# A change to a kernel

A Trainium2 kernel in raw Bass. Each change is traced through the code before it is run; then its result is given, and at the end why.

## The inputs

From the reference program:

~~~python
kernel_name = 'mk_xattn_ffn_d1_seqx_r4_51124d'
_drawn_inputs = setup_inputs
def setup_inputs(seed: int=0):
    np.random.seed(seed)
    _w = jnp.asarray
    def _rec_inputs():
        import jax
        import jax.numpy as jnp
        _rk = jax.random.key(seed)
        x = 7.22e-05 + 1 * jax.random.normal(jax.random.fold_in(_rk, 1), (2, 1024, 256), jnp.float32)
        _lenS = 1024 - jax.random.randint(jax.random.fold_in(_rk, 7), (2,), 0, max(1, 1024 // 4) + 1, jnp.int32)
        _lenS2 = 77 - jax.random.randint(jax.random.fold_in(_rk, 8), (2,), 0, max(1, 77 // 4) + 1, jnp.int32)
        _ctx_1024P = jax.random.normal(jax.random.fold_in(_rk, 11), (2, 16, 256), jnp.float32)
        _ctx_1024c = jax.random.dirichlet(jax.random.fold_in(_rk, 511), 0.3 * jnp.ones((16,), jnp.float32), (2, 77))
        _ctx_1024t = jnp.einsum('bsk,bkd->bsd', _ctx_1024c, _ctx_1024P)
        _ctx_1024t = _ctx_1024t * jax.lax.rsqrt(jnp.mean(jnp.square(_ctx_1024t)) + 1e-12) * 0.953939
        ctx_1024 = 4.13588e-05 + 0.999923 * (_ctx_1024t + 0.3 * jax.random.normal(jax.random.fold_in(_rk, 611), (2, 77, 256), jnp.float32))
        return (x, ctx_1024)
    x, ctx_1024 = _rec_inputs()
    def _L0_xattn_setup():
        import jax, jax.numpy as jnp
        import numpy as np
        N_HEAD = 16
        key = jax.random.key(seed)
        ks = jax.random.split(key, 5)
        b, l, d = (4, 512, 256)
        dh = d // N_HEAD
        return {'q': jax.random.normal(ks[0], (b, l, d), dtype=jnp.float32), 'kv': jax.random.normal(ks[1], (b, l, d), dtype=jnp.float32), 'Wq': jax.random.normal(ks[2], (d, d), dtype=jnp.float32) * 0.02, 'Wkv': jax.random.normal(ks[3], (2 * dh, d), dtype=jnp.float32) * 0.02, 'Wc': jax.random.normal(ks[4], (d, d), dtype=jnp.float32) * 0.02}
    _L0_xattn_all = _L0_xattn_setup()
    _L0_xattn_in = {k: v for k, v in _L0_xattn_all.items() if k in ('Wq', 'Wkv', 'Wc')}
    del _L0_xattn_all
    def _L0_ffn_setup():
        import jax, jax.numpy as jnp
        import numpy as np
        HIDDEN = 256
        INTER = 512
        NUM_EXPERTS = 8
        TOPK = 2
        STD = 0.02
        key = jax.random.key(seed)
        k1, k2, k3, k4 = jax.random.split(key, 4)
        return {'hidden_states': jax.random.normal(k1, (1, 512, HIDDEN), dtype=jnp.float32), 'w1': jax.random.normal(k2, (NUM_EXPERTS, 2 * INTER, HIDDEN), dtype=jnp.float32) * STD, 'w2': jax.random.normal(k3, (NUM_EXPERTS, HIDDEN, INTER), dtype=jnp.float32) * STD, 'router_w': jax.random.normal(k4, (NUM_EXPERTS, HIDDEN), dtype=jnp.float32) * STD}
    _L0_ffn_all = _L0_ffn_setup()
    _L0_ffn_in = {k: v for k, v in _L0_ffn_all.items() if k in ('w1', 'w2', 'router_w')}
    del _L0_ffn_all
    return {'x': x, 'ctx_1024': ctx_1024, 'L0_xattn_Wq': _L0_xattn_in['Wq'], 'L0_xattn_Wkv': _L0_xattn_in['Wkv'], 'L0_xattn_Wc': _L0_xattn_in['Wc'], 'L0_ffn_w1': _L0_ffn_in['w1'], 'L0_ffn_w2': _L0_ffn_in['w2'], 'L0_ffn_router_w': _L0_ffn_in['router_w']}
def setup_inputs(seed=0):
    import zlib
    import numpy as np
    out = dict(_drawn_inputs(seed))
    spreads = {}
    factors = {'L0_xattn_Wq': 8.0, 'L0_ffn_w1': 8.0, 'L0_ffn_w2': 8.0, 'L0_ffn_router_w': 8.0}
    for name, (base, spread) in spreads.items():
        noise = np.random.default_rng([zlib.crc32(name.encode()), seed]).standard_normal(out[name].shape)
        drawn = base * np.exp(spread * noise) if base else spread * noise
        out[name] = jnp.asarray(drawn.astype(out[name].dtype))
    for name, factor in factors.items():
        out[name] = (out[name] * factor).astype(out[name].dtype)
    return out
~~~

## The kernel

This version passes the check below. Parts that the changes do not touch are left out, as marked.

~~~python
import math
from contextlib import ExitStack
import concourse.bass as bass
from concourse import mybir
F32 = mybir.dt.float32
F32R = mybir.dt.float32r
F16 = mybir.dt.float16
BF16 = mybir.dt.bfloat16
I32 = mybir.dt.int32
U32 = mybir.dt.uint32
ALU = mybir.AluOpType
ACT = mybir.ActivationFunctionType
AX = mybir.AxisListType
ds = bass.ds
P = 128
D = 256
DC = D // P
B = 2
S = 1024
T = B * S // P
HT = 4
QW = HT * P
NH = T // HT
# ... lines 24 to 29 stand in the diff
SX = NK + 8
RW = D + 8
E = 8
FI = 512
FC = FI // P
BLK = 2 * S * B // P + E - 1
GR = 4
EARLY = 2 * 2 * QW // P - E + 1
LATE = BLK - EARLY
# ... lines 39 to 43 left out
EC = WC1 + WC2
NC = E * EC
# ... lines 46 to 49 left out
assert DH ** -0.5 == SCALE and NC % LR == 0 and T * E == P
STEPS = 4
SLOTS = 2 * STEPS
# ... lines 53 to 75 stand in the diff
    lows = nc.dram_tensor("lows", [NC, P, CW], BF16).ap()
    with ExitStack() as ctx:
        def sb(name, shape, dt=F32):
            return ctx.enter_context(nc.sbuf_tensor(name, shape, dt))
        def sem(name):
            return ctx.enter_context(nc.semaphore(name))
        ps = ctx.enter_context(nc.psum_tensor("ps", [P, 8, 512], F32))
# ... lines 83 to 96 left out
        ident = sb("ident", [P, P])
        tri = sb("tri", [P, P], BF16)
        ones = sb("ones", [P, P], BF16)
        sel = sb("sel", [P, H], F32R)
        slot4 = sb("slot4", [P, HT])
        X = sb("X", [P, T, D])
# ... lines 103 to 110 left out
        vc = sb("vc", [NK, B, 32])
# ... lines 112 to 129 left out
        pT = sb("pT", [P, 8, QW])
        uT = sb("uT", [P, 2, QW])
# ... lines 132 to 142 left out
        ef = sb("ef", [P, 2, HT])
        o12 = sb("o12", [P, 2, HT, E])
        pr = sb("pr", [P, 2, HT, E])
        cnt = sb("cnt", [P, HT, E], BF16)
        csum = sb("csum", [P, E])
        runs = sb("runs", [P, NH + 1, E], BF16)
        lm = sb("lm", [P, HT, E])
# ... lines 150 to 160 stand in the diff
        end = sb("end", [P, E])
        full = sb("full", [P, E])
        used = sb("used", [P, E])
        du = sb("du", [P, E])
        pickb = sb("pickb", [P, BLK], F16)
        eb = sb("eb", [P, BLK], I32)
        idx = sb("idx", [P, BLK], U32)
# ... lines 168 to 193 left out
        ebf, first, colb, tokp, idf = (scratch(LATE) for _ in range(5))
        ce = scratch(E * T).rearrange("p (e t) -> p e t", t=T)
# ... lines 196 to 224 left out
        consts = sem("consts")
# ... lines 226 to 259 left out
        ex_ok = sem("ex_ok")
        pv_mm = sem("pv_mm")
        ut_ok = sem("ut_ok")
        tu_mm = sem("tu_mm")
        rd_ok = sem("rd_ok")
        on_ok = sem("on_ok")
        o_tr = sem("o_tr")
        oT_ok = sem("oT_ok")
        wc_mm = sem("wc_mm")
        x2_ok = sem("x2_ok")
        g2_ok = sem("g2_ok")
# ... lines 271 to 286 left out
        run_ok = sem("run_ok")
        pre_mm = sem("pre_mm")
        sl_ok = sem("sl_ok")
        hot_ok = sem("hot_ok")
        tab_mm = sem("tab_mm")
        tab_ok = sem("tab_ok")
        tot_mm = sem("tot_mm")
# ... lines 294 to 296 left out
        idx_mm = sem("idx_mm")
        idx_ok = sem("idx_ok")
# ... lines 299 to 312 left out
        ob_ok = sem("ob_ok")
# ... lines 314 to 316 left out
        def _(sp):
# ... lines 318 to 351 left out
            def outer_lows(g):
                sp.wait_ge(pv_mm, NH * STEPS - 1 + g)
# ... lines 354 to 357 left out
            at = [0]
            def keep_until(stop):
                keep_lows(at[0], stop)
                at[0] = stop
# ... lines 362 to 371 left out
            keep_until(high_before(2, 7))
            keep_residual(1)
# ... lines 374 to 383 stand in the diff
            outer_lows(1)
            keep_residual(2)
# ... lines 386 to 389 left out
        def _(pool):
# ... lines 391 to 412 left out
            def splits(start, stop):
                for n in range(start, stop):
                    pool.wait_ge(hi_ok, n + 1)
                    if n >= LR:
                        pool.wait_ge(low_out[n % LR], 16 * (n // LR))
                    for h in range(2):
                        part = slice(2 * h * P, 2 * (h + 1) * P)
                        op = pool.tensor_tensor(low[:, n % LR, part], raw[:, n + 2, part], W[:, n, part].bitcast(F32),
                                                ALU.subtract)
                    op.then_inc(low_ok, 1)
            def deviations(v):
                pool.wait_ge(v2_ok, v + 1)
                pool.tensor_tensor(rs2[:], rs2[:], half[:], ALU.pow).then_inc(rs2_ok, 1)
                pool.tensor_scalar(nm2[:], mv2[:, :, 0], -1.0, None, ALU.mult).then_inc(ng2_ok, 1)
                pool.wait_ge(rs2_ok, v + 1)
                pool.wait_ge(ng2_ok, v + 1)
                pool.tensor_tensor(nm2[:], nm2[:], rs2[:], ALU.mult).then_inc(nm2_ok, 1)
            splits(0, high_before(1, 6))
# ... lines 431 to 437 stand in the diff
                pool.indirect_dma_start(out=xg[:, b % GR, :], out_offset=None,
                                        in_=rows[0:2 * QW, :] if b < EARLY else rows, in_offset=at_rows(b)
                                        ).then_inc(g_in[b % GR], 16)
            pool.wait_ge(idx_ok, 1)
            pool.wait_ge(xn2_ok, 2 * HT)
            pool.wait_ge(x2_out, 16 * 2)
            pool.wait_ge(rows_out, 16 * (2 + 2))
# ... lines 445 to 472 stand in the diff
            act.dma_start(CT, ctxT.rearrange("(c p) n -> p c n", p=P)).then_inc(gt_in, 16)
            act.dma_start(WQ, Wq.rearrange("(c p) n -> p c n", p=P)).then_inc(gt_in, 16)
# ... lines 475 to 491 left out
            act.copy(vv[:], ps[0:NK, 1, 160:160 + B * DH].rearrange("p (b n) -> p b n", b=B)).then_inc(kv_out, 1)
            highs = [0]
            def high(count):
                for _ in range(count):
                    n = highs[0]
                    if n >= NC:
                        return
                    highs[0] += 1
                    if n >= 2:
                        act.wait_ge(low_ok, n - 1)
                    if n % EC == 0:
                        act.wait_ge(raw_in[n // EC], 16)
                    act.copy(W[:, n, :], raw[:, n + 2, :]).then_inc(hi_ok, 1)
# ... lines 505 to 508 left out
            def q_high(u, j):
                act.wait_ge(q_mm, 2 * u + j + 1)
                act.copy(qh[:, u, j, :], ps[:, 4 + j, :]).then_inc(qh_ok, 1)
            def maxima_turned(u):
                act.wait_ge(mx_tr, u + 1)
                act.copy(mT[:], ps[:, 5, :]).then_inc(mT_ok, 1)
            def exps(u, s):
# ... lines 516 to 519 left out
                act.activation(pT[0:NK, 4 * (n % 2):4 * (n % 2) + 4, :], ps[0:NK, 0:4, :], ACT.Exp).then_inc(ex_ok, 1)
            def sums_out(u, s):
                n = u * STEPS + s
# ... lines 523 to 529 stand in the diff
            def weights(v):
                act.wait_ge(lm_ok, v + 1)
# ... lines 532 to 540 left out
            act.copy(WC[:, :, D:RW], ps[:, 2, 16:16 + DC * E].rearrange("p (c e) -> p c e", c=DC)).then_inc(wr_out, 1)
# ... lines 542 to 556 left out
            def x2_normal(v, tiles):
                act.wait_ge(nm2_ok, v + 1)
                act.wait_ge(rows_out, 32 + 16 * v)
                for i in tiles:
                    act.activation(xn2[:, i, :], X[:, v * HT + i, :], ACT.Identity, bias=nm2[:, i:i + 1],
                                   scale=rs2[:, i:i + 1]).then_inc(xn2_ok, 1)
            for u in range(NH - 1):
                for k in range(SLOTS):
# ... lines 565 to 572 left out
                    if u == 2 and k == 1:
                        weights(0)
# ... lines 575 to 593 stand in the diff
            sums_out(3, 3)
            heads_turned(3, 0)
            heads_turned(3, 1)
            def rows_in(b):
                act.wait_ge(gx_tr, b + 1)
                act.copy(x_hi, ps[:, 2, 0:D]).then_inc(xh_ok, 1)
                act.wait_ge(xh_ok, b + 1)
                act.copy(x_b, x_hi.bitcast(F32)).then_inc(xb_ok, 1)
            def result(b, j, first):
# ... lines 603 to 606 left out
                act.activation(ob[:, j, :], ps[:, 4, 0:D], ACT.Copy, scale=xg[:, j, ds(e + D, 1)]).then_inc(ob_ok, 1)
            def step(i, first, last):
                for j in range(GR if not last else BLK - i * GR):
                    b = i * GR + j
                    act.wait_ge(h_mm, b + 1)
                    act.activation(sg, ps[:, 0, :], ACT.Silu).then_inc(sg_ok, 1)
                    if not (last and b == BLK - 1):
                        rows_in(b + 1)
                    if not (first and j == 0):
                        result(b - 1, (j - 1) % GR, first)
                    act.wait_ge(y_tr, b + 1)
# ... lines 618 to 628 stand in the diff
                if i == EARLY // GR:
                    act.wait_ge(eb_ok, 2)
# ... lines 631 to 636 left out
        def _(dve):
            dve.wait_ge(iotas, 5)
            dve.tensor_scalar(ident[:], iota_f[:], iota_p[:, 0:1], None, ALU.is_equal).then_inc(consts, 1)
            dve.memset(ones_f, 1.0).then_inc(consts, 1)
            dve.memset(ones[:], 1.0).then_inc(consts, 1)
            dve.tensor_scalar(tri[:], iota_f[:], iota_p[:, 0:1], None, ALU.is_gt).then_inc(consts, 1)
            dve.tensor_scalar(row_i[:], iota_i[:], 31, None, ALU.bitwise_and).then_inc(consts, 1)
            dve.tensor_scalar(iota_i[:], iota_i[:], 4, 3, ALU.logical_shift_right, ALU.bitwise_and).then_inc(consts, 1)
            dve.wait_ge(consts, 6)
            dve.tensor_tensor(sel[:], row_i[:], iota_f[:, 0:H], ALU.is_equal).then_inc(consts, 1)
            dve.tensor_tensor(slot4[:], iota_i[:, 0:HT], iota_f[:, 0:HT], ALU.is_equal).then_inc(consts, 1)
            def moments(u):
                here = slice(u * HT, (u + 1) * HT)
                dve.wait_ge(x_in[u], 16)
                for t in range(u * HT, (u + 1) * HT):
                    dve.bn_stats(st[:, t, :], X[:, t, :]).then_inc(ln_st, 1)
# ... lines 653 to 703 left out
            def spread(b):
                counted, k1, kx, kp = mask_rows(b)
                dve.tensor_tensor(kb[:, b, 0], kp.unsqueeze(1).broadcast_to([P, HT, NK]),
                                  slot4[:].unsqueeze(2).broadcast_to([P, HT, NK]), ALU.mult).then_inc(kb_ok, 1)
                dve.tensor_scalar(vc[:, b, 0:DH], vv[:, b, :], cc[:, b:b + 1], None, ALU.mult).then_inc(kb_ok, 1)
                dve.tensor_copy(vc[:, b, DH:DH + 1], cc[:, b:b + 1]).then_inc(kb_ok, 1)
# ... lines 710 to 713 left out
            def maxima(u, k):
                t, j = divmod(k, 2)
                at = logit_bank(u * SLOTS + k)
                dve.wait_ge(l1_mm, u * SLOTS + k + 1)
                if u >= 2 and k == 0:
                    dve.wait_ge(mx_tr, u - 1)
                dve.tensor_reduce(mx[:, t, u % 2, j * 8:j * 8 + 8].rearrange("p (r h) -> p r h", r=2),
                                  ps[:, at:at + 2, 0:HT * NK].rearrange("p r (h n) -> p r h n", n=NK),
                                  AX.X, ALU.max, negate=True).then_inc(mx_ok, 1)
            def normalise(u, s):
                n = u * STEPS + s
                j, o = divmod(s, 2)
# ... lines 726 to 732 stand in the diff
                                  uv[:, :, :, 0:DH], rden[:].unsqueeze(3).broadcast_to([P, HT, 4, DH]), ALU.mult
                                  ).then_inc(on_ok, 1)
            def residual(v, i):
# ... lines 736 to 739 left out
                dve.tensor_tensor(X[:, q, :], X[:, q, :], ps[:, WC_AT[v][i], 0:D], ALU.add).then_inc(x2_ok, 1)
                dve.tensor_tensor(g2[:, i, :], ps[:, WC_AT[v][i], D:RW], x0[:, q, :], ALU.add).then_inc(g2_ok, 1)
                dve.wait_ge(x2_ok, q + 1)
                dve.bn_stats(st2[:, i, :], X[:, q, :]).then_inc(st2_ok, 1)
                dve.wait_ge(g2_ok, q + 1)
# ... lines 745 to 750 left out
            def choose(v):
# ... lines 752 to 754 left out
                dve.tensor_scalar(rs2[:], mv2[:, :, 1], EPS, None, ALU.add).then_inc(v2_ok, 1)
                dve.wait_ge(top, TOPS * v + 2 * HT)
                dve.tensor_copy(ef[:], j8[:, :, 0:2].rearrange("p t k -> p k t")).then_inc(top, 1)
# ... lines 758 to 765 left out
                dve.tensor_tensor(cnt[:], o12[:, 0], o12[:, 1], ALU.add).then_inc(cnt_s, 1)
                dve.wait_ge(cnt_s, v + 1)
                dve.tensor_reduce(csum[:], cnt[:].rearrange("p t e -> p e t"), AX.X, ALU.add).then_inc(run_ok, 1)
                dve.wait_ge(run_ok, 2 * v + 1)
                dve.tensor_tensor(runs[:, v + 1, :], runs[:, v, :], csum[:], ALU.add).then_inc(run_ok, 1)
            def scaled(v):
                wide = lambda a: a.unsqueeze(2).broadcast_to([P, HT, E])
                dve.wait_ge(rs2_ok, v + 1)
                dve.tensor_tensor(lm[:], g2[:], v8[:, :, 0:1].broadcast_to([P, HT, E]), ALU.subtract).then_inc(weigh, 1)
                dve.wait_ge(weigh, 4 * v + 1)
                dve.tensor_tensor(lm[:], lm[:], wide(rs2[:]), ALU.mult).then_inc(lm_ok, 1)
            def weighed(v):
                wide = lambda a: a.unsqueeze(2).broadcast_to([P, HT, E])
                dve.wait_ge(exr_ok, v + 1)
                dve.tensor_reduce(sme[:], ex[:], AX.X, ALU.add).then_inc(weigh, 1)
                dve.wait_ge(weigh, 4 * v + 2)
                dve.reciprocal(sme[:], sme[:]).then_inc(weigh, 1)
                dve.tensor_tensor(ex[:], ex[:], cnt[:], ALU.mult).then_inc(weigh, 1)
                dve.wait_ge(weigh, 4 * v + 4)
                dve.wait_ge(rows_out, 32 + 16 * v)
                dve.tensor_tensor(xr[:, :, D:RW], ex[:], wide(sme[:]), ALU.mult).then_inc(rows_ok, 1)
            LINKS = 6
# ... lines 788 to 810 stand in the diff
                columns(v)
            def hots(v, start, stop):
                for n in range(start, stop):
                    i = n % HT
                    dve.tensor_scalar(bval[:, n, :], iota_h[:, :, 0:HC], colf[:, n:n + 1], tok_f[:, v * HT + i:v * HT + i + 1],
                                      ALU.is_equal, ALU.mult).then_inc(hot_ok, 1)
                    dve.tensor_scalar(asel[:, n, :], iota_h[:, :, 0:HC], rmf[:, n:n + 1], None, ALU.is_equal).then_inc(hot_ok, 1)
            def table(v):
                dve.wait_ge(tab_mm, v + 1)
                if v == 0:
                    dve.tensor_copy(tab[:], ps[:, TABLE_AT[v], 320:320 + P]).then_inc(tab_ok, 1)
                else:
                    dve.wait_ge(tab_ok, v)
                    dve.tensor_tensor(tab[:], ps[:, TABLE_AT[v], 320:320 + P], tab[:], ALU.add).then_inc(tab_ok, 1)
            moments(0)
            dve.wait_ge(kv_in, 16)
            dve.tensor_copy(WKR.rearrange("p c (s w) -> p c s w", w=DH),
                            WKV[:, :, 0:DH].unsqueeze(2).broadcast_to([P, DC, P // DH, DH])).then_inc(kv_rep, 1)
# ... lines 829 to 831 left out
            dve.scalar_tensor_tensor(RT[:], ps[:, 2, 0:E].unsqueeze(1).broadcast_to([P, DC, E]), -1.0 / D, RT[:],
                                     ALU.mult, ALU.add).then_inc(rt_ok, 1)
            dve.wait_ge(rt_ok, 1)
            for b in range(B):
                dve.tensor_copy(GT[:, :, b, NK:SX], RT[:]).then_inc(gx_ok, 1)
            moments(2)
# ... lines 838 to 849 stand in the diff
            picks(0)
# ... lines 851 to 870 left out
            def link(ins):
                planned[0] += 1
                ins.then_inc(plan, 1)
                dve.wait_ge(plan, planned[0])
            def wide_e(a, n):
                return a.unsqueeze(1).broadcast_to([P, n, E])
            def find_blocks(ends, n):
                link(dve.tensor_tensor(ebc[:, 0:n], blk_f[:, 0:n].unsqueeze(2).broadcast_to([P, n, E]), wide_e(ends[:], n),
                                       ALU.is_ge))
                link(dve.tensor_reduce(ebf[:, 0:n], ebc[:, 0:n], AX.X, ALU.add))
            def early_blocks():
# ... lines 882 to 888 stand in the diff
                link(dve.tensor_reduce(end[:], cum[:], AX.X, ALU.add))
                find_blocks(end, EARLY)
                dve.tensor_scalar(eb[:, 0:EARLY], ebf[:, 0:EARLY], float(E - 1), None, ALU.min).then_inc(eb_ok, 1)
            def early_columns():
                link(dve.tensor_tensor(ebn[:, 0:EARLY], ebc[:, 0:EARLY], wide_e(full[:], EARLY), ALU.mult))
                link(dve.tensor_reduce(first[:, 0:EARLY], ebn[:, 0:EARLY], AX.X, ALU.add))
                link(dve.tensor_tensor(first[:, 0:EARLY], blk_f[:, 0:EARLY], first[:, 0:EARLY], ALU.subtract))
                link(dve.scalar_tensor_tensor(colb[:, 0:EARLY], ebf[:, 0:EARLY], float(T), first[:, 0:EARLY],
                                              ALU.mult, ALU.add))
# ... lines 898 to 904 stand in the diff
                link(dve.tensor_tensor(used[:], used[:], full[:], ALU.min))
# ... lines 906 to 912 stand in the diff
            def late_ends():
                link(dve.tensor_tensor(cum[:], lt8[:], wide_e(nb[:], E), ALU.mult))
                link(dve.tensor_reduce(end[:], cum[:], AX.X, ALU.add))
                link(dve.tensor_tensor(nb[:], du[:], nb[:], ALU.subtract))
# ... lines 917 to 922 stand in the diff
                link(dve.scalar_tensor_tensor(first, first, used[:, 0:1], blk_f[:, 0:LATE], ALU.add, ALU.add))
                link(dve.scalar_tensor_tensor(colb, ebf, float(T), first, ALU.mult, ALU.add))
                dve.tensor_scalar(pickb[:, EARLY:BLK], colb, iota_p[:, 0:1], None, ALU.is_equal).then_inc(pickb_ok, 1)
            def rows_late():
                dve.wait_ge(idx_mm, 2)
                link(dve.tensor_copy(tokp, ps[:, 7, 456:456 + LATE]))
                link(dve.tensor_scalar(idf, tokp, 0.0, spare[:, 0:1], ALU.is_equal, ALU.mult))
                dve.scalar_tensor_tensor(idx[:, EARLY:BLK], tokp, -1.0, idf, ALU.add, ALU.add).then_inc(idx_ok, 1)
            for u in range(NH - 1):
                v = u - 1
                for k in range(SLOTS):
# ... lines 934 to 963 left out
                    if u == 2 and k == 2:
                        hots(0, 3, 6)
# ... lines 966 to 988 stand in the diff
            def gated(b):
# ... lines 990 to 994 left out
            def step(i, blocks, last):
                for j in range(blocks):
                    b = i * GR + j
                    gated(b)
                    if not (last and j == blocks - 1):
                        rows_low(b + 1)
# ... lines 1001 to 1047 stand in the diff
                between(b)
                y_lows(b)
# ... lines 1050 to 1054 left out
        def _(pe):
# ... lines 1056 to 1122 left out
            def logits(u, k):
# ... lines 1124 to 1127 left out
                at, last = logit_bank(u * SLOTS + k), logit_last(u * SLOTS + k)
# ... lines 1129 to 1153 left out
            def scores_turned(u, s):
# ... lines 1155 to 1158 left out
                if n == 0:
                    pe.wait_ge(xT_ok, 2 * NH)
                    pe.wait_ge(sc_used, NH)
                else:
                    pe.wait_ge(ex_ok, n)
# ... lines 1164 to 1173 left out
            def fill(bank, count, width=4):
                for _ in range(count):
                    pe.matmul(ps[:, bank, 0:width * P].rearrange("p (n q) -> p n q", q=P), ones[:],
# ... lines 1177 to 1198 stand in the diff
                if g == 0 and v + 1 < NH:
                    pe.wait_ge(mT_ok, v + 2)
                if g == 0 and v == 1:
                    pe.wait_ge(sl_ok, 2)
                if g and HEADS_AT[v][0] == HEADS_AT[v][1]:
                    pe.wait_ge(oT_ok, 2 * v + 1)
# ... lines 1205 to 1209 left out
            def combine(v, i):
                pe.wait_ge(oT_ok, 2 * v + 2)
# ... lines 1212 to 1221 stand in the diff
            def ranks(v):
                pe.wait_ge(cnt_s, v + 1)
# ... lines 1224 to 1227 left out
                if v == 1:
                    pe.wait_ge(mx_ok, SLOTS * NH)
                if v >= 2:
                    pe.wait_ge(sl_ok, 2 * v)
# ... lines 1232 to 1240 left out
            def place(v):
                pe.wait_ge(hot_ok, 4 * HT * (v + 1))
                if v == 0:
                    pe.wait_ge(x2_ok, 2 * HT)
                    pe.wait_ge(g2_ok, 2 * HT)
                if v == 1:
                    pe.wait_ge(mx_ok, SLOTS * NH)
                if v >= 2:
                    pe.wait_ge(x2_ok, T)
                    pe.wait_ge(g2_ok, T)
                for n in range(2 * HT):
                    mm = pe.matmul(ps[:, TABLE_AT[v], 320:320 + P], bval[:, n, 0:P], asel[:, n, 0:P], start=(n == 0),
                                   stop=(n == 2 * HT - 1))
                mm.then_inc(tab_mm, 1)
# ... lines 1255 to 1288 left out
            logits(1, 0)
            turn_maxima(0)
# ... lines 1291 to 1304 stand in the diff
                    if k == 7:
                        turn_maxima(u + 1)
# ... lines 1307 to 1326 left out
                    if u >= 1 and k == 4:
                        combine(v, 1)
                    if u >= 1 and k == 5:
# ... lines 1330 to 1369 stand in the diff
                    mm = pe.transpose(ps[:, 2, c * P:(c + 1) * P], xg[:, j, c * P:(c + 1) * P], ident[:])
# ... lines 1371 to 1381 stand in the diff
                                           start=(k == 0 and c == 0), stop=(k == 2 and c == DC - 1))
                mm.then_inc(h_mm, 1)
# ... lines 1384 to 1393 left out
            def turn_y(b):
                pe.wait_ge(y_ok, b + 1)
                for c in range(FC):
                    mm = pe.transpose(ps[:, 3, c * P:(c + 1) * P], yb[:, c * P:(c + 1) * P], ident[:])
# ... lines 1398 to 1404 stand in the diff
                    b = i * GR + j
                    final = last and j == blocks - 1
# ... lines 1407 to 1412 left out
                    e_next = expert(b + 1) if j and not final else None
                    if aside:
                        amid(b)
                    if not (first and j == 0):
                        if not (first and j == 1):
                            pe.wait_ge(ob_ok, b - 1)
                        outer(b - 1, e_last)
                    if j == 0:
# ... lines 1421 to 1459 stand in the diff
            pe.wait_ge(ob_ok, BLK - 1)
            outer(BLK - 1, e)
# ... lines 1462 to 1488 left out
~~~

## The check

Each version is built for the chip and then run in the instruction-level simulator with its race detector on. The run must end, and the outputs must be finite and agree with the reference within bounds. A version can fail by a data race, a semaphore race, a deadlock, NaN or inf, wrong values, a read of memory that it has not written, or a refusal by the build. The simulator fills memory that was never written with NaN and refuses most reads of bytes that still belong to an earlier tile. The race detector takes semaphore waits and drains, with what follows from them, as order. Queue order serves between TensorE's matmuls and transposes, except in the row-tile case below; on another engine it does not order a compute instruction's write after an earlier compute instruction's read, whatever the distance. It also counts as data races, when nothing orders them, two engines on one PSUM bank and 32-partition quadrant, reads included; two matmuls from different row tiles of one tiling mode into one bank and quadrant; and two Pool instructions in which different Q7 cores both read or both write the same 16 partitions, the cores being counted from each operand's start partition. A wait on an engine's compute instruction covers its earlier compute instructions. Most reads of SBUF or PSUM bytes last written under another tensor's name are refused, padding included.

## Change 1, to the kernel above

~~~diff
--- before.py
+++ after.py
@@ -24,6 +24,7 @@
 HR = 3
 HC = -(-P // HR)
 HW = HR * HC
+ODD = 3
 NK = 77
 H = 16
 DH = D // H
@@ -53,23 +54,28 @@
 COUNTS = (6, 5)
 RANK_AT = (5, 6, 6, 6)
 TABLE_AT = (5, 7, 7, 5)
+TOTAL_AT = (7, 6)
 HEADS_AT = ((5, 5), (5, 5), (5, 7), (1, 3))
-WC_AT = ((5, 5, 5, 5), (5, 5, 5, 5), (5, 7, 5, 7), (5, 7, 5, 7))
+WC_AT = ((5, 5, 5, 5), (5, 5, 5, 5), (5, 5, 5, 5), (7, 5, 7, 5))
 LEAD = 2
 KB = 8
 CHAIN = 7
-HIGH_HEAD = (0, 0, 2, 0, 3)
-HIGH_SLOT = (2, 2, 2, 2, 2, 1, 1, 1)
+HIGH_HEAD = (0, 0, 2, 3, 4)
+HIGH_SLOT = ((2, 2, 2, 1, 2, 1, 1, 1), (2, 2, 2, 2, 2, 1, 1, 1), (2, 2, 2, 2, 2, 1, 1, 1))
 HIGH_FIRST = sum(HIGH_HEAD)
 def ahead(u, k):
     w, n = divmod(SLOTS * (u + 1) + k + LEAD, SLOTS)
     return (w, n) if w < NH else None
 def logit_bank(n):
     return 0 if n < SLOTS and n % 2 else 6
+def sums_bank(n):
+    return 6 if n >= SLOTS // 2 * (NH - 1) and n % 2 else 4
+def combined_last(n):
+    return max((m + 1 for m in range(n) if WC_AT[m // HT][m % HT] == WC_AT[n // HT][n % HT]), default=0)
 def logit_last(n):
     return max((m for m in range(n) if logit_bank(m) == logit_bank(n)), default=None)
 def high_before(u, k):
-    n = HIGH_FIRST + u * sum(HIGH_SLOT) + sum(HIGH_SLOT[:k])
+    n = HIGH_FIRST + sum(sum(slots) for slots in HIGH_SLOT[:u]) + sum(HIGH_SLOT[u][:k] if k else ())
     return min(NC, n)
 def build(nc, x, ctxT, Wq, WqT, WkvT, Wc, WcT, routerT, w, out):
     rows = nc.dram_tensor("rows", [(T + 1) * P, RW], F32).ap()
@@ -150,11 +156,11 @@
         ex = sb("ex", [P, HT, E])
         base = sb("base", [P, HT, E])
         sme = sb("sme", [P, HT])
-        slot = sb("slot", [P, 2 * HT])
-        sloti = sb("sloti", [P, 2 * HT], I32)
-        bki = sb("bki", [P, 2 * HT], I32)
-        rmi = sb("rmi", [P, 2 * HT], I32)
-        rmf = sb("rmf", [P, 2 * HT])
+        slot = sb("slot", [P, ODD * ODD])
+        sloti = sb("sloti", [P, ODD * ODD], I32)
+        bki = sb("bki", [P, ODD * ODD], I32)
+        rmi = sb("rmi", [P, ODD * ODD], I32)
+        rmf = sb("rmf", [P, ODD * ODD])
         colf = sb("colf", [P, 2 * HT])
         tab = sb("tab", [P, P], F16)
         nb = sb("nb", [P, E])
@@ -374,10 +380,8 @@
             keep_until(high_before(3, 0))
             inner_lows(4)
             inner_lows(5)
-            keep_until(high_before(3, 0) + 1)
             keep_rows(1)
             inner_lows(6)
-            keep_until(high_before(3, 0) + 2)
             inner_lows(7)
             keep_until(NC)
             outer_lows(0)
@@ -431,7 +435,7 @@
             deviations(0)
             splits(high_before(1, 6), high_before(2, 6))
             deviations(1)
-            splits(high_before(2, 6), NC)
+            splits(high_before(2, 6), high_before(3, 0))
             def at_rows(b):
                 return bass.IndirectOffsetOnAxis(ap=idx[:, b:b + 1], axis=0)
             def gather(b):
@@ -445,28 +449,33 @@
             def weights_pow(v):
                 pool.wait_ge(lm_ok, v + 1)
                 pool.tensor_tensor(ex[:], base[:], lm[:], ALU.pow).then_inc(exr_ok, 1)
-            for b in range(GR):
-                gather(b)
-            deviations(2)
-            weights_pow(2)
-            for b in range(GR, BLK + GR):
-                c = b - GR
-                pool.wait_ge(ob_ok, c + 1)
+            def scatter(c):
                 if c >= 1:
                     pool.wait_ge(sc_out, 16 * c)
                 if c == EARLY:
                     pool.wait_ge(x2_out, 16 * NH)
                 pool.indirect_dma_start(out=out[0:2 * QW, :] if c < EARLY else out, out_offset=at_rows(c),
                                         in_=ob[:, c % GR, :], in_offset=None, compute_op=ALU.add).then_inc(sc_out, 16)
+            for b in range(GR):
+                gather(b)
+            splits(high_before(3, 0), NC)
+            deviations(2)
+            weights_pow(2)
+            for b in range(GR, BLK + GR):
+                c = b - GR
+                pool.wait_ge(ob_ok, c + 1)
                 if b == EARLY:
+                    scatter(c)
                     pool.wait_ge(idx_ok, 2)
                     pool.wait_ge(rows_out, 16 * (NH + 2))
                 if b < BLK:
                     gather(b)
-                if b == GR:
+                if b == GR + 3:
+                    weights_pow(3)
+                if b != EARLY:
+                    scatter(c)
+                if b == GR + 1:
                     deviations(NH - 1)
-                if b == GR + 1:
-                    weights_pow(3)
             pool.wait_ge(sc_out, 16 * BLK)
         @block.scalar
         def _(act):
@@ -523,7 +532,7 @@
                 act.wait_ge(pv_mm, n + 1)
                 if n >= 2:
                     act.wait_ge(tu_mm, n - 1)
-                act.copy(uT[:, n % 2, :], ps[:, 4, :]).then_inc(ut_ok, 1)
+                act.copy(uT[:, n % 2, :], ps[:, sums_bank(n), :]).then_inc(ut_ok, 1)
             def heads_turned(v, g):
                 act.wait_ge(o_tr, 2 * v + g + 1)
                 act.copy(oT[:, 2 * g:2 * g + 2].rearrange("p t c q -> p (t c q)"), ps[:, HEADS_AT[v][g], :]).then_inc(oT_ok, 1)
@@ -575,19 +584,17 @@
                         x2_normal(0, (0, 1))
                     if u == 2 and k == 3:
                         x2_normal(0, (2, 3))
-                    high(HIGH_SLOT[k])
+                    high(HIGH_SLOT[u][k])
             weights(1)
             exps(3, 0)
+            x2_normal(1, (0, 1))
             heads_turned(2, 0)
             heads_turned(2, 1)
             exps(3, 1)
             sums_out(3, 0)
-            x2_normal(1, (0, 1))
-            high(1)
+            x2_normal(1, (2, 3))
             exps(3, 2)
             sums_out(3, 1)
-            x2_normal(1, (2, 3))
-            high(1)
             exps(3, 3)
             sums_out(3, 2)
             high(NC)
@@ -618,11 +625,14 @@
                     act.copy(y_hi, ps[:, 3, :]).then_inc(yh_ok, 1)
                     act.wait_ge(yh_ok, b + 1)
                     act.copy(y_b, y_hi.bitcast(F32)).then_inc(yb_ok, 1)
+                    if first and j == 0:
+                        x2_normal(2, (0, 1))
+                    if first and j == 1:
+                        x2_normal(2, (2, 3))
                     if first and j == 3:
                         x2_normal(3, (0, 1))
             act.wait_ge(eb_ok, 1)
             rows_in(0)
-            x2_normal(2, range(HT))
             step(0, True, False)
             x2_normal(3, (2, 3))
             for i in range(1, OPEN):
@@ -726,7 +736,7 @@
                 dve.wait_ge(tu_mm, n + 1)
                 if u and s == 0:
                     dve.wait_ge(o_tr, 2 * u)
-                uv = ps[:, 4, :].rearrange("p (t h w) -> p t h w", h=4, w=32)
+                uv = ps[:, sums_bank(n), :].rearrange("p (t h w) -> p t h w", h=4, w=32)
                 dve.reciprocal(rden[:], uv[:, :, :, DH]).then_inc(rd_ok, 1)
                 dve.wait_ge(rd_ok, n + 1)
                 dve.tensor_tensor(on[:].rearrange("p t (j r o w) -> p t j r o w", j=2, r=4, o=2)[:, :, j, :, o, :],
@@ -788,23 +798,25 @@
             def ranked(v, n, ins):
                 ins.then_inc(rt_l, 1)
                 dve.wait_ge(rt_l, LINKS * v + n)
+            def odd(t):
+                return t[:].rearrange("p (a b) -> p a b", b=ODD)
             def slots(v):
                 dve.wait_ge(pre_mm, v + 1)
-                if v % 2:
-                    dve.wait_ge(tot_mm, v // 2 + 1)
+                if v == 3:
+                    dve.wait_ge(tot_mm, 2)
                 rank = ps[:, RANK_AT[v], 320:320 + HT * E].rearrange("p (t e) -> p t e", e=E)
                 for k in range(2):
                     dve.tensor_tensor(pr[:, k], o12[:, k], rank, ALU.mult).then_inc(sl_ok, 1)
                 dve.wait_ge(sl_ok, 2 * v + 2)
-                ranked(v, 1, dve.tensor_reduce(slot[:], pr[:].rearrange("p k t e -> p (k t) e"), AX.X, ALU.add))
-                ranked(v, 2, dve.tensor_copy(sloti[:], slot[:]))
+                ranked(v, 1, dve.tensor_reduce(slot[:, 0:2 * HT], pr[:].rearrange("p k t e -> p (k t) e"), AX.X, ALU.add))
+                ranked(v, 2, dve.tensor_copy(sloti[:], odd(slot)))
             def columns(v):
-                ranked(v, 3, dve.tensor_scalar(rmi[:], sloti[:], P - 1, None, ALU.bitwise_and))
-                ranked(v, 4, dve.tensor_scalar(bki[:], sloti[:], 7, None, ALU.logical_shift_right))
+                ranked(v, 3, dve.tensor_scalar(rmi[:], odd(sloti), P - 1, None, ALU.bitwise_and))
+                ranked(v, 4, dve.tensor_scalar(bki[:], odd(sloti), 7, None, ALU.logical_shift_right))
                 if v:
                     dve.wait_ge(tab_mm, v)
-                ranked(v, 5, dve.tensor_copy(rmf[:], rmi[:]))
-                ranked(v, 6, dve.scalar_tensor_tensor(colf[:], ef[:].rearrange("p k t -> p (k t)"), float(T), bki[:],
+                ranked(v, 5, dve.tensor_copy(rmf[:], odd(rmi)))
+                ranked(v, 6, dve.scalar_tensor_tensor(colf[:], ef[:].rearrange("p k t -> p (k t)"), float(T), bki[:, 0:2 * HT],
                                                       ALU.mult, ALU.add))
             def places(v):
                 slots(v)
@@ -838,12 +850,13 @@
             moments(3)
             dve.memset(vc[:], 0.0).then_inc(consts, 1)
             dve.memset(du[:], 0.0).then_inc(consts, 1)
+            dve.memset(slot[:], 0.0).then_inc(consts, 1)
             dve.memset(base[:], math.e).then_inc(consts, 1)
             dve.memset(runs[:], 0.0).then_inc(consts, 1)
             dve.wait_ge(iotas, 12)
             dve.tensor_scalar(lt8[:], cum[:], 0.0, None, ALU.is_ge).then_inc(consts, 1)
             dve.memset(xr[:], 0.0).then_inc(pad_ok, 1)
-            dve.wait_ge(consts, 13)
+            dve.wait_ge(consts, 14)
             def q_lows(u):
                 q_low(u, 0)
                 q_low(u, 1)
@@ -882,7 +895,7 @@
                 dve.wait_ge(tot_mm, 1)
                 dve.wait_ge(x2_out, 16)
                 dve.wait_ge(xn2_ok, HT)
-                link(dve.scalar_tensor_tensor(ce, ps[:, 6, 456:456 + E].unsqueeze(2).broadcast_to([P, E, T]), 1.0 - P,
+                link(dve.scalar_tensor_tensor(ce, ps[:, TOTAL_AT[0], 456:456 + E].unsqueeze(2).broadcast_to([P, E, T]), 1.0 - P,
                                               k128[:].unsqueeze(1).broadcast_to([P, E, T]), ALU.add, ALU.is_gt))
                 link(dve.tensor_reduce(full[:], ce, AX.X, ALU.add))
                 link(dve.tensor_tensor(cum[:], lt8[:], wide_e(full[:], E), ALU.mult))
@@ -898,7 +911,7 @@
                 dve.tensor_scalar(pickb[:, 0:EARLY], colb[:, 0:EARLY], iota_p[:, 0:1], None, ALU.is_equal).then_inc(pickb_ok, 1)
             def rows_early():
                 dve.wait_ge(idx_mm, 1)
-                dve.tensor_scalar(idx[:, 0:EARLY], ps[:, 6, 456:456 + EARLY], -1.0, None, ALU.add).then_inc(idx_ok, 1)
+                dve.tensor_scalar(idx[:, 0:EARLY], ps[:, 7, 456:456 + EARLY], -1.0, None, ALU.add).then_inc(idx_ok, 1)
             def plan_used():
                 link(dve.tensor_tensor(used[:], full[:], end[:], ALU.subtract))
                 link(dve.tensor_scalar(used[:], used[:], float(EARLY), 0.0, ALU.add, ALU.max))
@@ -906,7 +919,7 @@
                 link(dve.tensor_tensor(du[:, 0:E - 1], used[:, 1:E], used[:, 0:E - 1], ALU.subtract))
             def late_counts():
                 dve.wait_ge(tot_mm, 2)
-                link(dve.tensor_tensor(ce, ps[:, 6, 456:456 + E].unsqueeze(2).broadcast_to([P, E, T]),
+                link(dve.tensor_tensor(ce, ps[:, TOTAL_AT[1], 456:456 + E].unsqueeze(2).broadcast_to([P, E, T]),
                                        k128[:].unsqueeze(1).broadcast_to([P, E, T]), ALU.is_gt))
                 link(dve.tensor_reduce(nb[:], ce, AX.X, ALU.add))
                 link(dve.tensor_tensor(nb[:], nb[:], used[:], ALU.subtract))
@@ -917,6 +930,7 @@
             def late_blocks():
                 find_blocks(end, LATE)
                 dve.tensor_scalar(eb[:, EARLY:BLK], ebf, float(E - 1), None, ALU.min).then_inc(eb_ok, 1)
+            def late_firsts():
                 link(dve.tensor_tensor(ebn, ebc, wide_e(nb[:], LATE), ALU.mult))
                 link(dve.tensor_reduce(first, ebn, AX.X, ALU.add))
             def late_columns():
@@ -966,23 +980,23 @@
                     if u == 2 and k == 3:
                         hots(0, 6, 8)
                         weighed(0)
-            places(1)
+            slots(1)
             normalise(2, 3)
+            columns(1)
             hots(1, 0, 8)
             weighed(1)
             residual(2, 0)
             normalise(3, 0)
             table(1)
             early_blocks()
+            early_columns()
             normalise(3, 1)
-            early_columns()
+            rows_early()
+            plan_used()
+            normalise(3, 2)
             residual(2, 1)
-            rows_early()
-            normalise(3, 2)
+            normalise(3, 3)
             residual(2, 2)
-            normalise(3, 3)
-            residual(2, 3)
-            choose(2)
             def rows_low(b):
                 dve.wait_ge(xh_ok, b + 1)
                 dve.tensor_tensor(x_lo, ps[:, 2, 0:D], x_hi.bitcast(F32), ALU.subtract).then_inc(xl_ok, 1)
@@ -1001,47 +1015,50 @@
                     y_lows(b)
             def between(b):
                 if b == 0:
+                    scaled(2)
+                    slots(2)
+                if b == 1:
+                    hots(2, 2, 4)
+                if b == 2:
+                    weighed(2)
+                if b == 3:
+                    hots(2, 4, 6)
+                if b == 4:
+                    columns(3)
+                if b == 5:
+                    hots(3, 6, 8)
+                if b == 6:
+                    late_blocks()
+            def behind(b):
+                if b == 0:
+                    residual(3, 0)
+                    columns(2)
+                    hots(2, 0, 2)
+                if b == 1:
                     residual(3, 1)
-                if b == 1:
-                    weighed(2)
+                    residual(3, 2)
                 if b == 2:
-                    hots(2, 3, 5)
+                    residual(3, 3)
+                    choose(3)
                 if b == 3:
-                    columns(3)
+                    hots(2, 6, 8)
+                    scaled(3)
+                    slots(3)
                 if b == 4:
-                    hots(3, 5, 7)
+                    hots(3, 0, 6)
                 if b == 5:
                     weighed(3)
-                if b == 6:
-                    late_columns()
-                if b == 7:
-                    rows_late()
-            def behind(b):
-                if b == 0:
-                    residual(3, 2)
-                    hots(2, 0, 3)
-                if b == 1:
-                    residual(3, 3)
-                    choose(3)
-                if b == 2:
-                    hots(2, 5, 8)
-                    scaled(3)
-                    slots(3)
-                if b == 3:
-                    hots(3, 0, 5)
-                if b == 4:
-                    hots(3, 7, 8)
                     table(2)
-                    plan_used()
                     late_counts()
-                if b == 5:
                     late_ends()
                     table(3)
-                    late_blocks()
+                if b == 6:
+                    late_firsts()
+                    late_columns()
+                    rows_late()
             rows_low(0)
-            scaled(2)
-            residual(3, 0)
-            places(2)
+            residual(2, 3)
+            choose(2)
             for b in range(OPEN * GR):
                 gated(b)
                 rows_low(b + 1)
@@ -1177,22 +1194,25 @@
                               tri[:].unsqueeze(1).broadcast_to([P, width, P]), start=True, stop=True)
             def sums(u, s):
                 n = u * STEPS + s
-                if n:
-                    pe.wait_ge(on_ok, n)
+                last = max((m for m in range(n) if sums_bank(m) == sums_bank(n)), default=None)
+                if last is not None:
+                    pe.wait_ge(on_ok, last + 1)
+                elif n:
+                    pe.wait_ge(sl_ok, 4)
                 else:
                     pe.wait_ge(ql_ok, 2 * NH)
                 if u == 0:
                     fill(4, 2)
                 pe.wait_ge(ex_ok, n + 1)
                 for r in range(4):
-                    mm = pe.matmul(ps[r * 32:(r + 1) * 32, 4, :], vc[:, u // 2, :], pT[0:NK, 4 * (n % 2) + r, :],
+                    mm = pe.matmul(ps[r * 32:(r + 1) * 32, sums_bank(n), :], vc[:, u // 2, :], pT[0:NK, 4 * (n % 2) + r, :],
                                    start=True, stop=True)
                 mm.then_inc(pv_mm, 1)
             def turn_sums(u, s):
                 n = u * STEPS + s
                 pe.wait_ge(ut_ok, n + 1)
                 for i in range(HT):
-                    mm = pe.transpose(ps[:, 4, i * P:(i + 1) * P], uT[:, n % 2, i * P:(i + 1) * P], ident[:])
+                    mm = pe.transpose(ps[:, sums_bank(n), i * P:(i + 1) * P], uT[:, n % 2, i * P:(i + 1) * P], ident[:])
                 mm.then_inc(tu_mm, 1)
             def turn_heads(v, g):
                 pe.wait_ge(on_ok, (v + 1) * STEPS)
@@ -1212,10 +1232,12 @@
                 if v == 0 and i == 0:
                     pe.wait_ge(wc_in, 32)
                     pe.wait_ge(wr_out, 1)
-                before = v * HT + i - (WC_AT[v][0] != WC_AT[v][1])
-                if before > 0 and (v, i) != (2, 1):
-                    pe.wait_ge(x2_ok, max(before, 2 * HT) if v == 2 else before)
-                    pe.wait_ge(g2_ok, max(before, 2 * HT) if v == 2 else before)
+                before = combined_last(v * HT + i)
+                if before:
+                    pe.wait_ge(x2_ok, before)
+                    pe.wait_ge(g2_ok, before)
+                if (v, i) == (3, 0):
+                    pe.wait_ge(idx_ok, 1)
                 for c in range(DC):
                     mm = pe.matmul(ps[:, WC_AT[v][i], 0:RW], oT[:, i, c, :], WC[:, c, :], start=(c == 0), stop=(c == DC - 1))
                 mm.then_inc(wc_mm, 1)
@@ -1291,14 +1313,12 @@
             logits(1, 1)
             def totals(g):
                 pe.wait_ge(run_ok, 2 * (2 * g + 2))
-                pe.matmul(ps[:, 6, 456:456 + E], ones[:], runs[:, 2 * g + 2, :], start=True, stop=True).then_inc(tot_mm, 1)
+                pe.matmul(ps[:, TOTAL_AT[g], 456:456 + E], ones[:], runs[:, 2 * g + 2, :], start=True, stop=True).then_inc(tot_mm, 1)
             def tokens(g):
                 pe.wait_ge(tab_ok, 2 * g + 2)
                 pe.wait_ge(pickb_ok, g + 1)
-                if g:
-                    pe.wait_ge(g2_ok, T)
                 at, n = (EARLY, LATE) if g else (0, EARLY)
-                pe.matmul(ps[:, 7 if g else 6, 456:456 + n], tab[:], pickb[:, at:at + n], start=True, stop=True).then_inc(idx_mm, 1)
+                pe.matmul(ps[:, 7, 456:456 + n], tab[:], pickb[:, at:at + n], start=True, stop=True).then_inc(idx_mm, 1)
             for u in range(NH - 1):
                 for k in range(SLOTS):
                     v = u - 1
@@ -1330,40 +1350,36 @@
                         combine(v, 3)
                     if u >= 1 and k == 7:
                         ranks(v)
-                    if u == 2 and k == 7:
-                        totals(0)
             scores_turned(3, 0)
             turn_sums(2, 3)
             fill(7, 2)
             turn_heads(2, 0)
             turn_heads(2, 1)
-            fill(4, 2)
             scores_turned(3, 1)
             sums(3, 0)
             combine(2, 0)
-            combine(2, 1)
             scores_turned(3, 2)
             turn_sums(3, 0)
             place(1)
+            totals(0)
             sums(3, 1)
             scores_turned(3, 3)
-            combine(2, 2)
             turn_sums(3, 1)
             sums(3, 2)
-            fill(6, 2)
+            combine(2, 1)
             tokens(0)
+            sums(3, 3)
+            fill(0, 2)
             turn_sums(3, 2)
-            combine(2, 3)
-            pe.wait_ge(ex_ok, NH * STEPS)
-            fill(0, 3)
-            sums(3, 3)
-            fill(0, 3)
+            fill(0, 2)
             turn_sums(3, 3)
-            fill(0, 3)
+            combine(2, 2)
+            fill(0, 2)
             turn_heads(3, 0)
             turn_heads(3, 1)
             fill(0, 3)
-            combine(3, 0)
+            combine(2, 3)
+            fill(0, 3)
             def turn_rows(j, value):
                 pe.wait_ge(g_in[j], value)
                 for c in range(DC):
@@ -1371,11 +1387,13 @@
                 mm.then_inc(gx_tr, 1)
             def chunk(t, n):
                 return t[:, ds(n, 1), :].rearrange("p a w -> p (a w)")
-            def inner(b, e):
+            def inner(b, e, amidst=None):
                 pe.wait_ge(xh_ok, b + 1)
                 pe.wait_ge(xl_ok, b + 1)
                 pe.wait_ge(xb_ok, b + 1)
                 for k, (part, wts) in enumerate(((x_hi, W), (x_lo, W), (x_b, W1lo))):
+                    if amidst and k == 2:
+                        amidst()
                     for c in range(DC):
                         for f in range(2):
                             mm = pe.matmul(ps[:, f, :], part[:, c * P:(c + 1) * P], chunk(wts, e * WC1 + (2 * c + f)),
@@ -1398,7 +1416,7 @@
                 mm.then_inc(y_tr, 1)
             def expert(b):
                 return pe.value_load(eb[0:1, ds(b, 1)], min_val=0, max_val=E - 1)
-            def step(i, first, last, aside=None):
+            def step(i, first, last, aside=False):
                 e_last = e = None
                 blocks = BLK - i * GR if last else GR
                 for j in range(blocks):
@@ -1421,39 +1439,39 @@
                         e = expert(b)
                         e_next = None if final else expert(b + 1)
                     turn_y(b)
-                    if aside:
-                        aside(b)
                     if not final:
-                        inner(b + 1, e_next)
+                        inner(b + 1, e_next, third if aside and b + 1 == 6 else None)
                     e_last, e = e, e_next
                 return e_last
-            def aside(b):
+            def third():
+                place(3)
+            def amid(b):
                 if b == 0:
+                    combine(3, 0)
+                    ranks(2)
+                if b == 1:
+                    combine(3, 1)
                     combine(3, 2)
-                if b == 1:
+                if b == 2:
                     combine(3, 3)
-            def amid(b):
-                if b == 2:
+                if b == 3:
                     ranks(3)
                     totals(1)
-                if b == 3:
+                if b == 4:
                     place(2)
-                if b == 5:
-                    place(3)
                 if b == 7:
                     tokens(1)
             turn_rows(0, 16)
-            ranks(2)
-            combine(3, 1)
+            pe.wait_ge(oT_ok, 2 * NH)
             pe.wait_ge(hi_ok, NC)
             pe.wait_ge(low1_in, 16 * E)
             pe.wait_ge(eb_ok, 1)
             inner(0, expert(0))
-            step(0, True, False, aside)
+            step(0, True, False, True)
             for i in range(1, OPEN):
                 if i == EARLY // GR:
                     pe.wait_ge(eb_ok, 2)
-                step(i, False, False, aside)
+                step(i, False, False, True)
             with pe.Fori(OPEN, LAST) as i:
                 step(i, False, False)
             e = step(LAST, False, True)
~~~

### Trace

1. The hunks in order.
- Constants: ODD = 3; TOTAL_AT = (7, 6); WC_AT rows 2 and 3 become (5,5,5,5) and (7,5,7,5); HIGH_HEAD changes, HIGH_SLOT is per half; sums_bank and combined_last are new.
- Tiles slot, sloti, bki, rmi, rmf grow from 8 to 9 columns.
- SP: two keep_until calls dropped before keep_until(NC).
- Pool: splits is cut at high_before(3, 0), its tail after the first gathers; scatter becomes a function; deviations and weights_pow move.
- ACT: sums_out reads sums_bank(n); x2_normal calls move and the two high(1) calls are dropped.
- DVE: normalise reads sums_bank(n); slots waits on tot_mm only for v == 3; odd views; one memset on consts; early_blocks and late_counts read TOTAL_AT; rows_early reads bank 7; late schedule moved.
- PE: sums and turn_sums use sums_bank; combine waits by combined_last; totals uses TOTAL_AT; tokens always uses bank 7; totals(0) now follows place(1); combines, ranks(2) and place(3) move.

2. The odd tiles. Does column 8 hold data before it is read? `dve.memset(slot[:], 0.0).then_inc(consts, 1)` fills all nine columns, the reduce writes `slot[:, 0:2 * HT]`, and `odd(slot)` reads 3 x 3 = 9 elements. The instructions that read an odd view write all of sloti, rmi, bki and rmf. colf takes `bki[:, 0:2 * HT]`, 8 against 8. A 2-D output beside a 3-D input of equal count also occurs in the kept `bval[:, n, :], iota_h[:, :, 0:HC]`. The consts wait rises from 13 to 14, matching the one added increment.

3. The weight counter. HIGH_HEAD sums to 9, against 5 before; HIGH_SLOT row 0 sums to 12 and the others to 13. `high` returns at NC and ACT still calls `high(NC)`. Pool's first cut is high_before(1, 6), and the splits go on from the same high_before values to NC, so each n is split once in order. Could Pool's gathers before `splits(high_before(3, 0), NC)` block ACT's high(NC)? They wait on idx_ok 1, which needs tokens(0) on PE. Before tokens(0), PE needs sums(3, 2), whose ex_ok 15 comes from exps(3, 2), issued before high(NC). pv_mm and ut_ok up to turn_sums(3, 1) come from sums_out(3, 1), also before it. No cycle shows in the printed lines.

4. Sums banks. For n = 12 to 15 the banks are 4, 6, 4, 6. sums(3, 1), n = 13, finds no earlier user of bank 6 and waits `sl_ok, 4`, the second product in slots(1), which has read the ranks of RANK_AT[1] = 6; the maxima precede that on DVE. sums(3, 2) waits on_ok 13, sums(3, 3) on_ok 14. ranks(2) returns to bank 6 after turn_heads(3, 0), which waits on_ok 16. Bank 6 is ordered.

5. Combines. combined_last(8) for (2, 0) gives 8, and (2, 1), (2, 2), (2, 3) give 9, 10, 11, all bank 5, each waited on x2_ok and g2_ok. (3, 0) is the first in bank 7, gives 0, and waits idx_ok 1, so rows_early has read bank 7. (3, 1) gives 12, (3, 2) gives 13, (3, 3) gives 14. These orders hold.

6. Bank 7 around place(1) and totals(0). PE now issues:
`place(1)`
`totals(0)`
`sums(3, 1)`.
TABLE_AT[1] = 7, so place(1) writes bank 7, columns 320:448, and its last matmul raises tab_mm to 2. TOTAL_AT[0] = 7, so totals(0) writes bank 7, columns 456:464, on all 128 partitions. DVE's table(1) waits `dve.wait_ge(tab_mm, v + 1)`, that is 2, then reads `ps[:, TABLE_AT[v], 320:320 + P]` on bank 7. Is that read ordered against the totals(0) write?

7. Test whether the write waits for the read. The only wait in totals is `pe.wait_ge(run_ok, 2 * (2 * g + 2))`, which is 4 for g = 0. run_ok reaches 4 in choose(1), before the ranks, hots(1) and table(1). tab_ok 2, which would mark the read done, is waited on by PE only in tokens(0), four calls after sums(3, 1). So the matmul does not wait for the read.

8. Test whether the read waits for the write. tab_mm 2 covers place(1) and earlier PE work, not the matmul behind it. tot_mm is raised by totals(0); DVE waits for tot_mm 1 in early_blocks, called after table(1). In the old code `if v % 2: dve.wait_ge(tot_mm, v // 2 + 1)` made slots(1) wait for tot_mm 1, well before table(1); the new `if v == 3:` removes that wait. DVE between hots(1) and table(1) has weighed(1), residual(2, 0) and normalise(3, 0). The printed wait in normalise is tu_mm n + 1 = 13, from turn_sums(3, 0), ahead of place(1); residual's opening lines are left out, but the combine it consumes, combine(2, 0), also precedes place(1). weighed(1) waits on exr_ok and rows_out, not on PE after place(1). No edge is found in either direction.

9. Do the disjoint columns save it? The Trainium skill, on the PSUM page, says that a matmul write and a VectorE read of the same bank and 32-partition quadrant collide even at different columns, with no arbitration, and that PSUM is to be guarded by bank and quadrant. The check counts it likewise. Once place(1) ends, PE has its operands ready while DVE wakes on the same tab_mm increment, so the two also fall close in time.

10. The other bank 7 and late users, briefly. early_blocks reads the totals after tot_mm 1. tokens(0) waits tab_ok 2 and pickb_ok 1; the latter comes after the totals read on DVE. totals(1) in bank 6 follows ranks(3), which waits sl_ok 6, and slots(3) waits tot_mm 2 before reading bank 6: the same pattern with its wait kept. place(2) waits x2_ok 16, covering residual(3, 2) in bank 7. place(3) runs inside inner(6), on hot_ok 64; hots(3, 6, 8) sits at between(5) on DVE and needs nothing from inner(6). tokens(1) waits tab_ok 4.

11. Pool's tail. EARLY = 2*2*512/128 - 8 + 1 = 9. At b = 9, scatter(5) comes before the idx_ok 2 wait; for other b the scatter follows the gather. c runs from 0 to BLK - 1 with one scatter each, so `sc_out, 16 * c` counts on.

12. Weighing. The banks, counts and odd views close, except one pair: the totals(0) matmul writes bank 7 while DVE's table(1) may read bank 7, with neither waiting for the other. The absence of order does not depend on a schedule. No earlier refusal, deadlock or unwritten read showed in the printed lines. The forecast is a data race by PSUM bank conflict, at the end of half 2's work and before the expert blocks.

Verdict before the run: it fails with a data race (chance of passing: 7 in 100).

### Result

The version failed with a data race.

~~~text
PsumBankConflict: PSUM bank conflict (core 0): DVE READ(ps) and the earlier PE WRITE(ps) both use PSUM bank 7, partitions 0-31, and nothing orders them: the earlier instruction is PE instruction #807 and engine DVE is only synchronized with PE instructions through #806.
Prior Instruction I-3797 :  PE Matmult wait:S[run_ok]>=4 out=[dt.float32@ps_set+4040:[[4096, 128], [1, 8]]] in=[dt.bfloat16@runs_set+16:[[40, 128], [1, 8]], dt.bfloat16@ones_set:[[128, 128], [1, 128]]] start_tensor_calc=True stop_tensor_calc=True tile_size=(128, 128) tile_position=(0, 0)  update:S[tot_mm]++1
Current Instruction I-2334 : DVE TensorTensor wait:S[tab_ok]>=1 out=[dt.float16@tab_set:[[128, 128], [1, 128]]] in=[dt.float32@ps_set+3904:[[4096, 128], [1, 128]], dt.float16@tab_set:[[128, 128], [1, 128]]] op=AluOpType.add  update:S[tab_ok]++1
~~~

## Trying a fix

Steps 6 to 9 found it: I-3797, the `totals(0)` matmul at bank 7 column 456, against I-2334, `table(1)`'s read from column 320. DVE knows PE through #806, the matmul is #807. The read must wait for `tot_mm` 1; holding PE on `tab_ok` would delay `sums(3, 1)`.

~~~diff
--- before.py
+++ after.py
@@ -988,4 +988,5 @@
             residual(2, 0)
             normalise(3, 0)
+            dve.wait_ge(tot_mm, 1)
             table(1)
             early_blocks()
~~~

`totals(0)` needs only `run_ok` 4 from choose(1) and follows place(1), so the new wait closes no cycle. The next PE write to bank 7, `tokens(0)`, waits for `tab_ok` 2 and `pickb_ok` 1. No count changes, and totals(1) already has its wait in slots(3). The remaining risk is a fault this one hid, in the moved late schedule or its left-out lines: the scratch tiles, `choose`, or the PE waits around `rows_late`. Chance of passing: 77 in 100.

The patched version failed with a data race.

~~~text
RaceCondition: Single-core race (core 0)
WRITE(oT) without proper synchronization with prior op READ(oT) which is PE instruction #870, but this WRITE is only synchronized with PE instructions through #866.
Prior Instruction I-3884 :  PE Matmult wait:S[g2_ok]>=11 out=[dt.float32@ps_set+2560:[[4096, 128], [1, 264]]] in=[dt.float32@WC_set:[[528, 128], [1, 264]], dt.float32@oT_set+768:[[1024, 128], [1, 128]]] start_tensor_calc=True stop_tensor_calc=False tile_size=(128, 128) tile_position=(0, 0) 
Current Instruction I-1141 : ACT TensorCopy wait:S[o_tr]>=8 out=[dt.float32@oT_set+512:[[1024, 128], [1, 512]]] in=[dt.float32@ps_set+1536:[[4096, 128], [1, 512]]]  update:S[oT_ok]++1
~~~

### A second try, on top of the first

The run shows the bank 7 fault gone; another that it hid now shows. ACT I-1141 is `heads_turned(3, 1)`: it writes `oT` from offset 512, tiles 2 and 3, on `o_tr` 8. PE I-3884, #870, belongs to `combine(2, 3)`, which reads tile 3 at offset 768 and waits for `g2_ok` 11. The change moved `combine(2, 3)` behind `turn_heads(3, 1)`, so `o_tr` 8, PE #866, no longer covers that read, and half 3's heads may replace half 2's. The ACT copy must follow `combine(2, 3)`, the twelfth `wc_mm` increment. A wait on ACT supplies that and keeps the new PE order. `combine(2, 0)`, `combine(2, 1)` and `combine(2, 2)` precede both `turn_heads` calls of half 3, so `heads_turned(3, 0)` needs nothing more.

~~~diff
--- before.py
+++ after.py
@@ -601,4 +601,5 @@
             sums_out(3, 3)
             heads_turned(3, 0)
+            act.wait_ge(wc_mm, 3 * HT)
             heads_turned(3, 1)
             def rows_in(b):
~~~

`wc_mm` 12 comes from `combine(2, 3)`, which orders both of its `oT` reads before the copy. That combine needs `residual(2, 2)`, whose own combine PE has already issued, so no cycle shows. The next `wc_mm` increment, in `combine(3, 0)`, follows PE's wait for `oT_ok` 8 and cannot race with the new wait. The remaining risk is a third fault in the reordered expert phase, where `choose`, `result` and some PE waits are left out. Chance of passing: 72 in 100.

The patched version passed the check.

The run of the second try shows both reports gone; the patched version was not run on a chip. The last patch cures the `oT` fault: the ACT copy now follows the combine that reads tile 3. It adds a wait and moves no call. It gives up overlap between that copy, tile 2 included, and `combine(2, 3)`. Calling `combine(2, 3)` before `turn_heads(3, 1)` would also serve. Each patch was the only new hunk in its run.

## Why change 1 failed

For the bank, the deciding rule is one bank and 32-partition quadrant, whatever the columns. It stands in the check and in the Trainium skill's PSUM page. In the first kernel the totals lay in bank 6 and `slots(1)` waited for them.

That page reports `PSUM_COLLISION` and wrong data for a matmul write overlapping a VectorE read, so on a chip the run can end in that error with wrong data when the two overlap.

For `oT`, the rule is that a buffer may be refilled only after its last reader, and a wait on one PE matmul or transpose covers, of PE's own matmuls and transposes, only that one and the earlier ones. In the first kernel `combine(2, 3)` stood before both `turn_heads` calls of half 3, so the `o_tr` wait in `heads_turned` covered its reads as well. The change put it behind them and left that wait as it was.

The trace in hindsight. The forecast was right for the first fault. Steps 6 to 9 decided it: same bank, no wait from `totals` on the read, and `tab_mm` stopping one matmul short.

Step 7 miscounts: "four calls after sums(3, 1)". `tokens(0)` is the fifth call after it, behind `scores_turned(3, 3)`, `turn_sums(3, 1)`, `sums(3, 2)` and `combine(2, 1)`; the conclusion stands.

Step 8 rested partly on the left-out opening of `residual`, as it said; the message settles that no such line gives an edge. It also names tu_mm as the printed wait in `normalise` and passes over `dve.wait_ge(o_tr, 2 * u)`, which is 6 there; `turn_heads(2, 1)` raises that before `place(1)`, so it gives no edge either. Step 7 places run_ok 4 in `choose(1)`, whose call is not printed.

Step 3 is wrong that pv_mm comes from `sums_out`: PE's `sums` raises it, and `sums_out` waits on it and raises ut_ok; the finding of no cycle does not depend on this.

Step 12 counts one unordered pair and misses the one on `oT`: step 5 looked only at the banks, not at the tile that the moved combine reads. The first message does not report the `oT` race. The run of the first try does, and the patched version passes with a wait on `wc_mm` for it.

To carry over. When a small matmul is moved into a PSUM bank that another engine reads, check that waits or drains, with what follows from them, order the two: either the matmul is held until after the read, or what the reader waits for covers that matmul, directly or through another engine that waited for it, and not only an earlier one on the PE queue. Disjoint columns in the same 32-partition quadrant do not help, and a wait dropped elsewhere may have been the only cover. When a matmul is moved later on that queue, check also who refills its operands, and on which semaphore.
